# A change to a kernel

A Trainium2 kernel in raw Bass. Each change is traced through the code before it is run; then its result is given, and at the end why.

## The inputs

From the reference program:

~~~python
kernel_name = 'mk_adj_ffn_d1_adj_r2_e019e5'
_drawn_inputs = setup_inputs
def setup_inputs(seed: int=0):
    np.random.seed(seed)
    _w = jnp.asarray
    def _rec_inputs():
        import jax
        import jax.numpy as jnp
        _gk = jax.random.key(seed)
        x = -0.0005207 + 1.001 * jax.random.normal(jax.random.fold_in(_gk, 1), (8192, 128), jnp.float32)
        _a = jax.random.bernoulli(jax.random.fold_in(_gk, 2), 0.000488281, (8192, 8192))
        _a = jnp.logical_or(_a, jnp.swapaxes(_a, -1, -2))
        _a = jnp.logical_or(_a, jnp.eye(8192, dtype=bool))
        _af = _a.astype(jnp.float32)
        _af = _af * jax.random.uniform(jax.random.fold_in(_gk, 3), (8192, 8192), jnp.float32, 0.05, 1)
        adj = _af
        return (x, adj)
    x, adj = _rec_inputs()
    def _L0_gnn_setup():
        import jax, jax.numpy as jnp
        import numpy as np
        N = 4096
        F_IN = 128
        F_OUT = 128
        key = jax.random.key(seed)
        k1, k2, k3 = jax.random.split(key, 3)
        H = jax.random.normal(k1, (N, F_IN), dtype=jnp.float32)
        A_tilde = jax.random.uniform(k2, (N, N), dtype=jnp.float32)
        limit = np.sqrt(6.0 / (F_IN + F_OUT)).astype(np.float32)
        W = jax.random.uniform(k3, (F_IN, F_OUT), dtype=jnp.float32, minval=-limit, maxval=limit)
        return {'H': H, 'A_tilde': A_tilde, 'W': W}
    _L0_gnn_all = _L0_gnn_setup()
    _L0_gnn_in = {k: v for k, v in _L0_gnn_all.items() if k in ('W',)}
    del _L0_gnn_all
    def _L0_ffn_setup():
        import jax, jax.numpy as jnp
        import numpy as np
        B, K, D = (256, 16, 128)
        E = 32
        H = int(D * 0.25)
        key = jax.random.key(seed)
        ks = jax.random.split(key, 7)
        d_rs = D ** (-0.5)
        h_rs = H ** (-0.5)
        x = jax.random.normal(ks[0], (B, K, D), dtype=jnp.float32)
        router_w = jax.random.uniform(ks[1], (E, D), jnp.float32, -d_rs, d_rs)
        router_b = jax.random.uniform(ks[2], (E,), jnp.float32, -d_rs, d_rs)
        W1 = jax.random.uniform(ks[3], (E, D, H), jnp.float32, -h_rs, h_rs)
        b1 = jax.random.uniform(ks[4], (E, H), jnp.float32, -h_rs, h_rs)
        W2 = jax.random.uniform(ks[5], (E, H, D), jnp.float32, -d_rs, d_rs)
        b2 = jax.random.uniform(ks[6], (E, D), jnp.float32, -d_rs, d_rs)
        return {'x': x, 'router_w': router_w, 'router_b': router_b, 'W1': W1, 'b1': b1, 'W2': W2, 'b2': b2}
    _L0_ffn_all = _L0_ffn_setup()
    _L0_ffn_in = {k: v for k, v in _L0_ffn_all.items() if k in ('router_w', 'router_b', 'W1', 'b1', 'W2', 'b2')}
    del _L0_ffn_all
    return {'x': x, 'adj': adj, 'L0_gnn_W': _L0_gnn_in['W'], 'L0_ffn_router_w': _L0_ffn_in['router_w'], 'L0_ffn_router_b': _L0_ffn_in['router_b'], 'L0_ffn_W1': _L0_ffn_in['W1'], 'L0_ffn_b1': _L0_ffn_in['b1'], 'L0_ffn_W2': _L0_ffn_in['W2'], 'L0_ffn_b2': _L0_ffn_in['b2']}
def setup_inputs(seed=0):
    import zlib
    import numpy as np
    out = dict(_drawn_inputs(seed))
    spreads = {}
    factors = {'L0_ffn_b1': 4.286}
    for name, (base, spread) in spreads.items():
        noise = np.random.default_rng([zlib.crc32(name.encode()), seed]).standard_normal(out[name].shape)
        drawn = base * np.exp(spread * noise) if base else spread * noise
        out[name] = jnp.asarray(drawn.astype(out[name].dtype))
    for name, factor in factors.items():
        out[name] = (out[name] * factor).astype(out[name].dtype)
    return out
~~~

## The kernel

This version passes the check below.

~~~python
from contextlib import ExitStack
import concourse.bass as bass
from concourse import mybir
def gnn_ffn_kernel(nc, x, adj, gnn_w, router_w, router_b, w1, b1, w2, b2, out):
    F32, BF16 = mybir.dt.float32, mybir.dt.bfloat16
    ALU, ACT, AX = mybir.AluOpType, mybir.ActivationFunctionType, mybir.AxisListType
    N, D = x.shape
    E, _, HID = w1.shape
    P = 128
    SQ = 32
    A = B = P // SQ
    G = A * B
    ROWS = G * SQ
    STRIPS = N // ROWS
    TQ = 4
    QS = STRIPS // TQ
    HB = B // 2
    CW = HB * TQ * SQ
    KEEP = [4] * 4 + [3] * 7 + [2] * 5
    EC = P // HID
    SLICES = E // EC
    EPS = 1e-5
    BIG = 1e30
    RAW = 3
    SLOTS = 20
    SLOTS2 = 13
    BANKS1, BANKS2 = 5, 4
    ACT_GROUPS = 11
    LOOK = 10
    SLACK = 6
    LATE = 4
    def kept(s, t):
        return t <= s + KEEP[s]
    chunks1 = [(s, q, h) for s in range(STRIPS) for q in reversed(range(QS)) for h in range(2)]
    order2 = [s for s in reversed(range(STRIPS)) if not kept(s, STRIPS - 1)]
    chunks2 = [(s, q, h) for s in order2 for q in range(QS) if not kept(s, TQ * q + TQ - 1) for h in range(2)]
    chunks = chunks1 + chunks2
    def pieces_of(n):
        s, q, h = chunks[n]
        return [(s, t, h) for t in range(TQ * q, TQ * q + TQ) if kept(s, t) == (n < len(chunks1))]
    turned_order = [p for n in range(len(chunks)) for p in pieces_of(n)]
    landed = {p: i for i, p in enumerate(turned_order)}
    left = {s: [p for p in turned_order if p[0] == s and p[1] < s] for s in range(STRIPS)}
    column = {s: [(r, s, h) for r in range(s + 1) if kept(r, s) for h in range(2)] for s in range(STRIPS)}
    phase1 = [p for s in range(STRIPS) for p in left[s] + column[s]]
    phase2 = turned_order[len(phase1):]
    product = phase1 + phase2
    N1 = len(phase1)
    place = {p: i for i, p in enumerate(product)}
    def ends(part):
        found = {}
        for p in part:
            found[p[0]] = (found.get(p[0], (p,))[0], p)
        return found
    opens = {f for part in (phase1, phase2) for f, _ in ends(part).values()}
    done_1 = {s: place[l] + 1 for s, (_, l) in ends(phase1).items()}
    done_2 = {s: place[l] + 1 for s, (_, l) in ends(phase2).items()}
    closes = {l for part in (phase1, phase2) for _, l in ends(part).values()}
    before = {s: place[(left[s] + column[s])[max(0, len(left[s]) - LATE)]] for s in range(STRIPS)}
    slots = [("turned", k, len(product)) for k in range(SLOTS)]
    slots += [("g", s, before[s]) for s in range(0, STRIPS, 2)]
    slots += [("prod", s, done_1[s]) for s in range(0, STRIPS, 2)]
    slot_of, slot_free = {}, {}
    last = dict.fromkeys(slots, -1)
    reached = 0
    for i, p in enumerate(turned_order):
        while landed[product[reached]] < i:
            reached += 1
        free = [k for k in slots if place[p] < k[2] and (i < N1 or k[1] < SLOTS2)]
        k = min(free, key=lambda k: (0, k[2]) if last[k] < reached - SLACK else (1, last[k]))
        slot_of[p], slot_free[p] = k, last[k] + 1
        last[k] = place[p]
    saved_1 = {s: s + 1 for s in range(STRIPS)}
    saved_2 = {s: STRIPS + 1 + i for i, s in enumerate(order2)}
    save_at = {}
    for s in range(STRIPS):
        save_at.setdefault(max(t for t in range(STRIPS) if kept(s, t)) + 1, []).append(s)
    ffn = [s for s in range(STRIPS) if s not in order2] + order2
    start = [(len(phase2) - 1) * n // (STRIPS - 1) for n in range(STRIPS)]
    STEP = (0, 3, 5, 7, 9)
    for n, s in enumerate(ffn):
        assert s not in order2 or start[n] >= done_2[s] - 1 - N1
    steps_at = {}
    QUARTERS = 4
    for n in range(STRIPS):
        if 0 < n < STRIPS:
            steps_at.setdefault(start[n], []).append(("emit", n - 1))
        for k, d in enumerate(STEP[:4]):
            steps_at.setdefault(start[n] + d, []).append((("message", "flip", "route", "choose")[k], n))
        for c in range(QUARTERS):
            steps_at.setdefault(start[n] + STEP[4], []).append(("experts", n, c))
    end = len(phase2) - 1
    assert start[-1] == end and start[-2] + STEP[3] < end
    for i in [i for i in steps_at if i >= start[-2] + STEP[4]]:
        del steps_at[i]
    m, n = STRIPS - 2, STRIPS - 1
    steps_at[end] = [("message", n), ("experts", m, 0), ("experts", m, 1), ("flip", n), ("experts", m, 2),
                     ("route", n), ("experts", m, 3), ("choose", n), ("emit", m)]
    steps_at[end] += [("experts", n, c) for c in range(QUARTERS)] + [("emit", n)]
    steps_at[start[-2] + STEP[0]] = [("emit", m - 1), ("message", m)]
    TAIL = end + 1
    adj_v = adj.rearrange("(q g t r) c -> q t r g c", q=QS, g=G, t=TQ, r=SQ)
    x_v = x.rearrange("(q a b t r) f -> q t a r b f", q=QS, a=A, b=B, t=TQ, r=SQ)
    out_v = out.rearrange("(q a b t r) f -> q t a r b f", q=QS, a=A, b=B, t=TQ, r=SQ)
    ctx = ExitStack()
    with ctx:
        def sb(name, shape, dt=F32):
            return ctx.enter_context(nc.sbuf_tensor(name, shape, dt))
        def sem(name):
            return ctx.enter_context(nc.semaphore(name))
        raw = sb("raw", [P, RAW, G, CW])
        turned = sb("turned", [P, SLOTS, HB, ROWS])
        g = sb("g", [P, STRIPS, B, D])
        prod = sb("prod", [P, STRIPS, ROWS])
        rowscale = sb("rowscale", [P, STRIPS, B])
        root = sb("root", [P, B])
        part = sb("part", [P, 2, G, 2 * QS])
        part_q = sb("part_q", [P, G])
        ident = sb("ident", [P, P])
        quads = sb("quads", [P, A, SQ])
        eps = sb("eps", [P, 1])
        w_sb = sb("w_sb", [P, D])
        rw_nat = sb("rw_nat", [E, D])
        rw_t = sb("rw_t", [P, E])
        rb = sb("rb", [P, E])
        b1_nat = sb("b1_nat", [SLICES, P])
        b1_t = sb("b1_t", [P, SLICES])
        b2_sb = sb("b2_sb", [3 * E, D])
        b2_rest = sb("b2_rest", [3 * E, D])
        b2_part = sb("b2_part", [3 * E, 3, D], BF16)
        b2_sum = sb("b2_sum", [3 * E, D], BF16)
        off = sb("off", [E, E, HID], BF16)
        count = sb("count", [P, B, E])
        xs = sb("xs", [P, 2, B, D])
        stats = sb("stats", [P, B, 6])
        mv = sb("mv", [P, B, 2])
        rstd = sb("rstd", [P, 2, B])
        y_t1 = sb("y_t1", [P, B * P])
        best = sb("best", [P, B])
        first = sb("first", [P, B])
        def spare(k, at, size):
            return turned[:, SLOTS2 + k, :, :].rearrange("p b r -> p (b r)")[:, at:at + size]
        w1_sb = spare(0, 0, E * HID).rearrange("p (e h) -> p e h", e=E)
        w2_sb = spare(1, 0, SLICES * D).rearrange("p (c d) -> p c d", c=SLICES)
        hid = spare(2, 0, 2 * B * P).rearrange("p (k r) -> p k r", k=2)
        x1 = spare(3, 0, 2 * B * D).rearrange("p (k b d) -> p k b d", k=2, b=B)
        y_t = [y_t1[:, :], spare(4, 0, B * P)]
        y = spare(6, 0, B * D).rearrange("p (b d) -> p b d", b=B)
        hot_t = [spare(5, k * B * P // 2, B * P // 2).bitcast(BF16)[0:3 * E, :] for k in range(2)]
        logit, hit = (spare(4, B * P + k * B * E, B * E).rearrange("p (b e) -> p b e", b=B) for k in range(2))
        onehot = spare(5, B * P, 3 * B * E).rearrange("p (b k e) -> p b k e", b=B, k=3)
        def slot(p):
            kind, k, _ = slot_of[p]
            if kind == "turned":
                return turned[:, k, :, :]
            return prod[:, k:k + HB, :] if kind == "prod" else g[:, k:k + HB, :, :].rearrange("p k b d -> p k (b d)")
        banks = [ctx.enter_context(nc.psum_tensor(f"bank{i}", [P, 512], F32)) for i in range(8)]
        open_1, open_2 = banks[0:4] + banks[6:7], banks[0:4]
        pz = banks[4:6]
        po = banks[6]
        pm = banks[7]
        raw_in = [sem(f"raw_in{i}") for i in range(RAW)]
        raw_summed = sem("raw_summed")
        raw_by_act = sem("raw_by_act")
        piece_turned = sem("piece_turned")
        piece_used = sem("piece_used")
        prod_saved = sem("prod_saved")
        const_pool = sem("const_pool")
        const_dma = sem("const_dma")
        experts_in = sem("experts_in")
        const_turned = sem("const_turned")
        const_kept = sem("const_kept")
        x_in = [sem(f"x_in{i}") for i in range(2)]
        norm_var = sem("norm_var")
        norm_root = sem("norm_root")
        ln_ready = sem("ln_ready")
        ln_turned = sem("ln_turned")
        ln_t_kept = sem("ln_t_kept")
        xw_ready = sem("xw_ready")
        sums_part = sem("sums_part")
        sums_full = sem("sums_full")
        sums_root = sem("sums_root")
        g_ready = sem("g_ready")
        dve_chain = sem("dve_chain")
        b2_split = sem("b2_split")
        f_prod_turned = sem("f_prod_turned")
        f_msg = sem("f_msg")
        f_y = sem("f_y")
        f_y_turned = sem("f_y_turned")
        f_y_t = sem("f_y_t")
        f_logits = sem("f_logits")
        f_onehot = sem("f_onehot")
        f_hot_turned = sem("f_hot_turned")
        f_hot = sem("f_hot")
        f_z = sem("f_z")
        f_hid = sem("f_hid")
        f_o_part = sem("f_o_part")
        f_ffn_t = sem("f_ffn_t")
        f_out_turned = sem("f_out_turned")
        f_res = sem("f_res")
        stored = [sem(f"stored{i}") for i in range(2)]
        def as_read(bank):
            return bank[:, :].rearrange("p (a b r) -> p a b r", a=A, b=B)
        def by_share(v):
            return v.rearrange("p (b a r) -> p a b r", a=A, b=B)
        CONST_DMAS = 7
        CHUNK_IN = 16 * A
        block = ctx.enter_context(nc.Block())
        @block.sync
        def _(sp):
            for n, (s, q, h) in enumerate(chunks):
                if n >= RAW:
                    m = n - RAW
                    if pieces_of(m):
                        sp.wait_ge(piece_turned, landed[pieces_of(m)[-1]] + 1)
                    else:
                        sp.wait_ge(raw_summed, m + 1)
                    if m < len(chunks1):
                        sp.wait_ge(raw_by_act, ACT_GROUPS * (m + 1))
                for a in range(A):
                    col = (q * A + a) * 2 * CW + h * CW
                    sp.dma_start(raw[SQ * a:SQ * a + SQ, n % RAW, :, :],
                                 adj_v[s // TQ, s % TQ, :, :, col:col + CW]).then_inc(raw_in[n % RAW], 16)
        @block.gpsimd
        def _(pool):
            pool.memset(ident[:, :], 0.0).then_inc(const_pool, 1)
            pool.memset(quads[:, :, :], 0.0).then_inc(const_pool, 1)
            pool.memset(off[:, :, :], 0.0).then_inc(const_pool, 1)
            pool.memset(eps[:, :], EPS).then_inc(const_pool, 1)
            pool.wait_ge(const_pool, 4)
            pool.iota(count[:, :, :], pattern=[[0, B], [1, E]], base=-E, channel_multiplier=0,
                      allow_small_or_imprecise_dtypes=True).then_inc(const_pool, 1)
            pool.affine_select(out=ident[:, :], in_=ident[:, :], compare_op=ALU.not_equal, fill=1.0, base=0,
                               pattern=[[-1, P]], channel_multiplier=1).then_inc(const_pool, 1)
            pool.affine_select(out=off[:, :, :], in_=off[:, :, :], compare_op=ALU.is_equal, fill=-BIG, base=0,
                               pattern=[[1, E], [0, HID]], channel_multiplier=-1).then_inc(const_pool, 1)
            for a in range(A):
                pool.affine_select(out=quads[:, :, :], in_=quads[:, :, :], compare_op=ALU.not_equal, fill=1.0,
                                   base=-SQ * a, pattern=[[0, A], [-1, SQ]], channel_multiplier=1)\
                    .then_inc(const_pool, 1)
                pool.wait_ge(const_pool, 8 + a)
            def load_x(k, s):
                if 2 <= k < STRIPS + 2:
                    pool.wait_ge(ln_turned, k - 1)
                elif k >= 2:
                    pool.wait_ge(f_y, k - 1 - STRIPS)
                for a in range(A):
                    pool.dma_start(xs[SQ * a:SQ * a + SQ, k % 2, :, :], x_v[s // TQ, s % TQ, a])\
                        .then_inc(x_in[k % 2], 16)
            for s in range(STRIPS):
                load_x(s, s)
            load_x(STRIPS, ffn[0])
            pool.wait_ge(piece_used, N1)
            pool.dma_start(w1_sb, w1.rearrange("e d h -> d e h")).then_inc(experts_in, 16)
            pool.dma_start(w2_sb, w2.rearrange("(c e) h d -> (e h) c d", e=EC)).then_inc(experts_in, 16)
            for n in range(STRIPS):
                if n + 1 < STRIPS:
                    load_x(STRIPS + n + 1, ffn[n + 1])
                s = ffn[n]
                pool.wait_ge(f_res, n + 1)
                for a in range(A):
                    pool.dma_start(out_v[s // TQ, s % TQ, a], x1[SQ * a:SQ * a + SQ, n % 2, :, :])\
                        .then_inc(stored[n % 2], 16)
            for i in range(2):
                pool.wait_ge(stored[i], STRIPS // 2 * A * 16)
        @block.scalar
        def _(act):
            act.dma_start(w_sb[:, :], gnn_w).then_inc(const_dma, 16)
            act.dma_start(rw_nat[:, :], router_w).then_inc(const_dma, 16)
            act.dma_start(b1_nat[:, :], b1.rearrange("(c e) h -> c (e h)", e=EC)).then_inc(const_dma, 16)
            for k in range(3):
                act.dma_start(b2_sb[E * k:E * k + E, :], b2).then_inc(const_dma, 16)
            act.dma_start(rb[:, :], router_b.rearrange("(o e) -> o e", o=1).broadcast_to((P, E)))\
                .then_inc(const_dma, 16)
            act.wait_ge(const_turned, 1)
            nc.scalar.activation(rw_t[:, :], pm[:, 0:E], ACT.Copy)
            nc.scalar.activation(b1_t[:, :], pm[:, E:E + SLICES], ACT.Copy).then_inc(const_kept, 1)
            act.wait_ge(const_pool, 4)
            def norm_root_(k):
                act.wait_ge(norm_var, k + 1)
                if k >= 2:
                    act.wait_ge(ln_ready if k <= STRIPS else f_y,
                                k - 1 if k <= STRIPS else k - 1 - STRIPS)
                nc.scalar.activation(rstd[:, k % 2, :], mv[:, :, 1], ACT.Sqrt, bias=eps[:, 0:1])\
                    .then_inc(norm_root, 1)
            def turned_ln(s):
                act.wait_ge(ln_turned, s + 1)
                if s >= 1:
                    act.wait_ge(xw_ready, s)
                nc.scalar.activation(y_t[0], pz[0][:, :], ACT.Copy).then_inc(ln_t_kept, 1)
            def save(s):
                act.wait_ge(piece_used, done_1[s])
                nc.scalar.activation(by_share(prod[:, s, :]), as_read(open_1[s % BANKS1]), ACT.Copy).then_inc(prod_saved, 1)
            discard = [pm[:, i * CW:i * CW + CW] for i in range(2)]
            act.wait_ge(const_kept, 1)
            norm_root_(0)
            for n, (s, q, h) in enumerate(chunks1):
                act.wait_ge(raw_in[n % RAW], CHUNK_IN * (n // RAW + 1))
                if h == 0 and q == QS - 1 and s >= 2:
                    act.wait_ge(sums_part, s - 1)
                for i in range(ACT_GROUPS):
                    k = ACT_GROUPS * n + i
                    if k >= 2:
                        act.wait_ge(raw_by_act, k - 1)
                    nc.scalar.activation(discard[k % 2], raw[:, n % RAW, i, :], ACT.Copy,
                                         accum_out=part[:, s % 2, i, 2 * q + h:2 * q + h + 1])\
                        .then_inc(raw_by_act, 1)
                if h == 1 and q == QS - 1 and s + 1 < STRIPS:
                    norm_root_(s + 1)
                if h == 0 and q == 1:
                    turned_ln(s)
                    for r in save_at.get(s, []):
                        save(r)
                if h == 1 and q == 0:
                    act.wait_ge(sums_full, s + 1)
                    for a in range(A):
                        ins = nc.scalar.activation(root[SQ * a:SQ * a + SQ, :],
                                                   pz[0][SQ * a:SQ * a + SQ, B * a:B * a + B], ACT.Sqrt)
                    ins.then_inc(sums_root, 1)
            for r in save_at[STRIPS]:
                save(r)
            def message(n):
                s = ffn[n]
                act.wait_ge(f_prod_turned, n + 1)
                if n >= 2:
                    act.wait_ge(stored[n % 2], n // 2 * A * 16)
                for b in range(B):
                    ins = nc.scalar.activation(x1[:, n % 2, b, :], pm[:, b * D:b * D + D], ACT.Relu,
                                               scale=rowscale[:, s, b:b + 1])
                ins.then_inc(f_msg, 1)
                norm_root_(STRIPS + n)
            def flip(n):
                act.wait_ge(f_y_turned, n + 1)
                nc.scalar.activation(y_t[n % 2], pm[:, :], ACT.Copy).then_inc(f_y_t, 1)
            def choose(n):
                act.wait_ge(f_hot_turned, n + 1)
                nc.scalar.activation(hot_t[n % 2], pm[0:3 * E, :], ACT.Copy).then_inc(f_hot, 1)
            def experts(n, quarter):
                for c in range(2 * quarter, 2 * quarter + 2):
                    k = SLICES * n + c
                    act.wait_ge(f_z, k + 1)
                    if k >= 2:
                        act.wait_ge(f_o_part, k - 1)
                    nc.scalar.activation(hid[:, k % 2, :], pz[(c + 1) % 2][:, :], ACT.Relu, bias=b1_t[:, c:c + 1])\
                        .then_inc(f_hid, 1)
                if quarter == QUARTERS - 1:
                    act.wait_ge(f_o_part, SLICES * (n + 1))
                    nc.scalar.activation(prod[:, ffn[n], :], po[:, :], ACT.Relu).then_inc(f_ffn_t, 1)
            for i in range(TAIL):
                for what, *n in steps_at.get(i, []):
                    if what == "message":
                        message(*n)
                    elif what == "flip":
                        flip(*n)
                    elif what == "choose":
                        choose(*n)
                    elif what == "experts":
                        experts(*n)
        @block.vector
        def _(dve):
            links = [0]
            def chain(ins):
                links[0] += 1
                ins.then_inc(dve_chain, 1)
                dve.wait_ge(dve_chain, links[0])
            def layer_norm(k, src, dst, done):
                for b in range(B):
                    ins = nc.vector.bn_stats(stats[:, b, :], src[:, b, :])
                chain(ins)
                for b in range(B):
                    ins = nc.vector.bn_aggr(mv[:, b, :], stats[:, b, :])
                ins.then_inc(norm_var, 1)
                dve.wait_ge(norm_root, k + 1)
                chain(nc.vector.reciprocal(rstd[:, k % 2, :], rstd[:, k % 2, :]))
                for b in range(B):
                    ins = nc.vector.tensor_scalar(dst[:, b, :], src[:, b, :], mv[:, b, 0:1], rstd[:, k % 2, b:b + 1],
                                                  ALU.subtract, ALU.mult)
                ins.then_inc(done, 1)
            def norm_x(s):
                dve.wait_ge(x_in[s % 2], 64 * (s // 2 + 1))
                layer_norm(s, xs[:, s % 2, :, :], xs[:, s % 2, :, :], ln_ready)
            def turn(n):
                for p in pieces_of(n):
                    if slot_free[p] > 0:
                        dve.wait_ge(piece_used, slot_free[p])
                    src = raw[:, n % RAW, :, :].rearrange("p g (b t c) -> p g b t c", b=HB, t=TQ)
                    dst = slot(p).rearrange("p b (g r) -> p g b r", r=SQ)
                    nc.vector.transpose(dst, src[:, :, :, p[1] % TQ, :]).then_inc(piece_turned, 1)
            def finish_sums(s):
                dve.wait_ge(sums_root, s + 1)
                chain(nc.vector.reciprocal(rowscale[:, s, :], root[:, :]))
                dve.wait_ge(xw_ready, s + 1)
                nc.vector.tensor_tensor(g[:, s, :, :], pz[1][:, :].rearrange("p (b f) -> p b f", b=B),
                                        rowscale[:, s, :].unsqueeze(2).broadcast_to((P, B, D)),
                                        ALU.mult).then_inc(g_ready, 1)
            dve.wait_ge(const_dma, 16 * CONST_DMAS)
            chain(nc.vector.tensor_copy(b2_part[:, 0, :], b2_sb[:, :]))
            chain(nc.vector.tensor_tensor(b2_rest[:, :], b2_sb[:, :], b2_part[:, 0, :], ALU.subtract))
            chain(nc.vector.tensor_copy(b2_part[:, 1, :], b2_rest[:, :]))
            chain(nc.vector.tensor_tensor(b2_rest[:, :], b2_rest[:, :], b2_part[:, 1, :], ALU.subtract))
            chain(nc.vector.tensor_copy(b2_part[:, 2, :], b2_rest[:, :]))
            for k in range(3):
                ins = nc.vector.tensor_copy(b2_sum[E * k:E * k + E, :], b2_part[E * k:E * k + E, k, :])
            ins.then_inc(b2_split, 1)
            norm_x(0)
            for n, (s, q, h) in enumerate(chunks1):
                dve.wait_ge(raw_in[n % RAW], CHUNK_IN * (n // RAW + 1))
                nc.vector.tensor_reduce(part[:, s % 2, ACT_GROUPS:G, 2 * q + h], raw[:, n % RAW, ACT_GROUPS:G, :],
                                        AX.X, ALU.add).then_inc(raw_summed, 1)
                if h == 1 and q == 0:
                    dve.wait_ge(raw_summed, n + 1)
                    dve.wait_ge(raw_by_act, ACT_GROUPS * (n + 1))
                    if s >= 1:
                        dve.wait_ge(sums_full, s)
                    nc.vector.tensor_reduce(part_q[:, :], part[:, s % 2, :, :], AX.X, ALU.add)\
                        .then_inc(sums_part, 1)
                turn(n)
                if h == 1 and q == 0:
                    finish_sums(s)
                if h == 1 and q == QS - 1 and s + 1 < STRIPS:
                    norm_x(s + 1)
            def turn_chunk(n):
                dve.wait_ge(raw_in[n % RAW], CHUNK_IN * (n // RAW + 1))
                turn(n)
            def merge(s):
                dve.wait_ge(piece_used, done_2[s])
                dve.wait_ge(prod_saved, STRIPS)
                nc.vector.tensor_tensor(by_share(prod[:, s, :]), as_read(open_2[s % BANKS2]),
                                        by_share(prod[:, s, :]), ALU.add).then_inc(prod_saved, 1)
            def message(n):
                k = STRIPS + n
                dve.wait_ge(x_in[k % 2], 64 * (k // 2 + 1))
                dve.wait_ge(f_msg, n + 1)
                chain(nc.vector.tensor_tensor(x1[:, n % 2, :, :], xs[:, k % 2, :, :], x1[:, n % 2, :, :], ALU.add))
                if n >= 1:
                    dve.wait_ge(f_y_turned, n)
                layer_norm(k, x1[:, n % 2, :, :], y, f_y)
            def route(n):
                def wide(v):
                    return v.unsqueeze(2).broadcast_to((P, B, E))
                dve.wait_ge(f_logits, n + 1)
                chain(nc.vector.tensor_tensor(logit[:, :, :], pm[:, 0:B * E].rearrange("p (b e) -> p b e", b=B),
                                              rb[:, :].unsqueeze(1).broadcast_to((P, B, E)), ALU.add))
                chain(nc.vector.tensor_reduce(best[:, :], logit[:, :, :], AX.X, ALU.max))
                chain(nc.vector.tensor_tensor(hit[:, :, :], logit[:, :, :], wide(best[:, :]), ALU.is_equal))
                chain(nc.vector.tensor_tensor(hit[:, :, :], hit[:, :, :], count[:, :, :], ALU.mult))
                chain(nc.vector.tensor_reduce(first[:, :], hit[:, :, :], AX.X, ALU.min))
                if n >= 1:
                    dve.wait_ge(f_hot_turned, n)
                nc.vector.tensor_tensor(onehot, count[:, :, :].unsqueeze(2).broadcast_to((P, B, 3, E)),
                                        first[:, :].unsqueeze(2).unsqueeze(3).broadcast_to((P, B, 3, E)),
                                        ALU.is_equal)\
                    .then_inc(f_onehot, 1)
            def emit(n):
                dve.wait_ge(f_out_turned, n + 1)
                nc.vector.tensor_tensor(x1[:, n % 2, :, :], pz[0][:, :].rearrange("p (b f) -> p b f", b=B),
                                        x1[:, n % 2, :, :], ALU.add).then_inc(f_res, 1)
            todo = list(range(len(chunks1), len(chunks)))
            for i in range(TAIL):
                while todo and landed[pieces_of(todo[0])[-1]] - N1 < i + LOOK:
                    turn_chunk(todo.pop(0))
                if i < len(phase2) and phase2[i] in closes:
                    merge(phase2[i][0])
                for what, *n in steps_at.get(i, []):
                    if what == "message":
                        message(*n)
                    elif what == "route":
                        route(*n)
                    elif what == "emit":
                        emit(*n)
        @block.tensor
        def _(pe):
            pe.wait_ge(const_pool, 11)
            pe.wait_ge(const_dma, 16 * CONST_DMAS)
            nc.tensor.transpose(pm[:, 0:E], rw_nat[:, :], ident[0:E, 0:E])
            nc.tensor.transpose(pm[:, E:E + SLICES], b1_nat[:, :], ident[0:SLICES, 0:SLICES])\
                .then_inc(const_turned, 1)
            pe.wait_ge(const_kept, 1)
            def multiply(p):
                s, t, h = p
                pe.wait_ge(piece_turned, landed[p] + 1)
                if place[p] < N1:
                    bank = open_1[s % BANKS1]
                    if p in opens and s >= BANKS1:
                        pe.wait_ge(prod_saved, saved_1[s - BANKS1])
                else:
                    bank = open_2[s % BANKS2]
                    if p in opens:
                        earlier = [saved_2[r] for r in order2 if r % BANKS2 == s % BANKS2 and r > s]
                        pe.wait_ge(prod_saved, max(earlier, default=STRIPS))
                for b in range(HB):
                    ins = nc.tensor.matmul(bank[:, :], g[:, t, HB * h + b, :], slot(p)[:, b, :],
                                           start=(b == 0 and p in opens), stop=(b == HB - 1 and p in closes))
                ins.then_inc(piece_used, 1)
            def turn_ln(s):
                pe.wait_ge(ln_ready, s + 1)
                if s >= 1:
                    pe.wait_ge(sums_root, s)
                for b in range(B):
                    ins = nc.tensor.transpose(pz[0][:, b * P:b * P + P], xs[:, s % 2, b, :], ident[:, :])
                ins.then_inc(ln_turned, 1)
            def times_w(s):
                pe.wait_ge(ln_t_kept, s + 1)
                if s >= 1:
                    pe.wait_ge(g_ready, s)
                for b in range(B):
                    ins = nc.tensor.matmul(pz[1][:, b * D:b * D + D], y_t[0][:, b * P:b * P + P], w_sb[:, :],
                                           start=True, stop=True)
                ins.then_inc(xw_ready, 1)
            def sum_quads(s):
                pe.wait_ge(sums_part, s + 1)
                nc.tensor.matmul(pz[0][:, 0:G], quads[:, :, :], part_q[:, :], start=True, stop=True)\
                    .then_inc(sums_full, 1)
            turn_ln(0)
            for s in range(STRIPS):
                late = max(0, len(left[s]) - LATE)
                for p in left[s][:late]:
                    multiply(p)
                times_w(s)
                sum_quads(s)
                for p in left[s][late:]:
                    multiply(p)
                pe.wait_ge(g_ready, s + 1)
                for p in column[s]:
                    multiply(p)
                if s + 1 < STRIPS:
                    turn_ln(s + 1)
            def message(n):
                s = ffn[n]
                pe.wait_ge(prod_saved, saved_2.get(s, STRIPS))
                if n >= 1:
                    pe.wait_ge(f_hot, n)
                for b in range(B):
                    ins = nc.tensor.transpose(pm[:, b * D:b * D + D], prod[:, s, b * P:b * P + P], ident[:, :])
                ins.then_inc(f_prod_turned, 1)
            def flip(n):
                pe.wait_ge(f_y, n + 1)
                pe.wait_ge(f_msg, n + 1)
                for b in range(B):
                    ins = nc.tensor.transpose(pm[:, b * P:b * P + P], y[:, b, :], ident[:, :])
                ins.then_inc(f_y_turned, 1)
            def route(n):
                pe.wait_ge(f_y_t, n + 1)
                for b in range(B):
                    ins = nc.tensor.matmul(pm[:, b * E:b * E + E], y_t[n % 2][:, b * P:b * P + P], rw_t[:, :],
                                           start=True, stop=True)
                ins.then_inc(f_logits, 1)
            def choose(n):
                pe.wait_ge(f_onehot, n + 1)
                for b in range(B):
                    ins = nc.tensor.transpose(pm[0:3 * E, b * P:b * P + P], onehot[:, b, :, :], ident[:, :])
                ins.then_inc(f_hot_turned, 1)
            def experts(n, quarter):
                def hidden(c):
                    k = SLICES * n + c
                    if k == 0:
                        pe.wait_ge(experts_in, 32)
                    if c == 0:
                        pe.wait_ge(f_hot, n + 1)
                    if c == 1 and n >= 1:
                        pe.wait_ge(f_res, n)
                    if k >= 2:
                        pe.wait_ge(f_hid, k - 1)
                    bank = pz[(c + 1) % 2]
                    nc.tensor.matmul(bank[:, :], w1_sb[:, EC * c:EC * c + EC, :], y_t[n % 2],
                                     start=True, stop=False)
                    nc.tensor.matmul(bank[:, :], off[:, EC * c:EC * c + EC, :], hot_t[n % 2][0:E, :],
                                     start=False, stop=True).then_inc(f_z, 1)
                def output(c):
                    k = SLICES * n + c
                    if c == 0:
                        if n == 0:
                            pe.wait_ge(b2_split, 1)
                        else:
                            pe.wait_ge(f_ffn_t, n)
                        nc.tensor.matmul(po[:, :], b2_sum[:, :], hot_t[n % 2], start=True, stop=False)
                    pe.wait_ge(f_hid, k + 1)
                    nc.tensor.matmul(po[:, :], w2_sb[:, c, :], hid[:, k % 2, :], start=False,
                                     stop=(c == SLICES - 1)).then_inc(f_o_part, 1)
                for c in range(2 * quarter, 2 * quarter + 2):
                    hidden(c)
                    if c > 0:
                        output(c - 1)
                if quarter == QUARTERS - 1:
                    output(SLICES - 1)
            def emit(n):
                pe.wait_ge(f_ffn_t, n + 1)
                for b in range(B):
                    ins = nc.tensor.transpose(pz[0][:, b * P:b * P + P], prod[:, ffn[n], b * P:b * P + P], ident[:, :])
                ins.then_inc(f_out_turned, 1)
            for i in range(TAIL):
                if i < len(phase2):
                    multiply(phase2[i])
                for what, *n in steps_at.get(i, []):
                    {"message": message, "flip": flip, "route": route, "choose": choose,
                     "experts": experts, "emit": emit}[what](*n)
_INS = ["x", "adj", "L0_gnn_W", "L0_ffn_router_w", "L0_ffn_router_b", "L0_ffn_W1", "L0_ffn_b1", "L0_ffn_W2",
        "L0_ffn_b2"]
def kernel(**inputs):
    import numpy as np
    import concourse.bacc as bacc
    from concourse.bass_utils import run_bass_kernel_spmd
    nc = bacc.Bacc("TRN2", target_bir_lowering=False, num_devices=1)
    arrays, args = {}, []
    for name in _INS:
        a = np.ascontiguousarray(inputs[name])
        arrays[f"in_{name}"] = a
        args.append(nc.dram_tensor(f"in_{name}", a.shape, mybir.dt.from_np(a.dtype), kind="ExternalInput").ap())
    shape = arrays["in_x"].shape
    args.append(nc.dram_tensor("out_0", shape, mybir.dt.float32, kind="ExternalOutput").ap())
    gnn_ffn_kernel(nc, *args)
    r = run_bass_kernel_spmd(nc, [arrays], core_ids=[0])
    return r.results[0]["out_0"]
~~~

## The check

Each version is built for the chip and then run in the instruction-level simulator with its race detector on. The run must end, and the outputs must be finite and agree with the reference within bounds. A version can fail by a data race, a semaphore race, a deadlock, NaN or inf, wrong values, a read of memory that it has not written, or a refusal by the build. The simulator fills memory that was never written with NaN and refuses most reads of bytes that still belong to an earlier tile. The race detector takes semaphore waits and drains, with what follows from them, as order. Queue order serves between TensorE's matmuls and transposes, except in the row-tile case below; on another engine it does not order a compute instruction's write after an earlier compute instruction's read, whatever the distance. It also counts as data races, when nothing orders them, two engines on one PSUM bank and 32-partition quadrant, reads included; two matmuls from different row tiles of one tiling mode into one bank and quadrant; and two Pool instructions in which different Q7 cores both read or both write the same 16 partitions, the cores being counted from each operand's start partition. A wait on an engine's compute instruction covers its earlier compute instructions. Most reads of SBUF or PSUM bytes last written under another tensor's name are refused, padding included.

## Change 1, to the kernel above

~~~diff
--- before.py
+++ after.py
@@ -27,7 +27,7 @@
     BANKS1, BANKS2 = 5, 4
     ACT_GROUPS = 11
     LOOK = 10
-    SLACK = 6
+    SLACK = 2
     LATE = 4
     def kept(s, t):
         return t <= s + KEEP[s]
@@ -64,7 +64,7 @@
     last = dict.fromkeys(slots, -1)
     reached = 0
     for i, p in enumerate(turned_order):
-        while landed[product[reached]] < i:
+        while landed[product[reached]] < i and (i >= N1 or product[reached][1] < p[0]):
             reached += 1
         free = [k for k in slots if place[p] < k[2] and (i < N1 or k[1] < SLOTS2)]
         k = min(free, key=lambda k: (0, k[2]) if last[k] < reached - SLACK else (1, last[k]))
~~~

### Trace

1. Hunk 1: `SLACK = 6` becomes 2. It feeds only `last[k] < reached - SLACK`, so it alters `slot_of` and `slot_free`: which `turned`, `g` or `prod` slot a piece gets, and which `piece_used` value `turn` waits for. Hunk 2: in phase 1 `reached` now also stops at a product piece whose t is not below the strip being turned. No shape, bank, semaphore or increment changes.

2. Can the new table overwrite live bytes? `turn` waits `piece_used >= slot_free[p]`, which is `last[k] + 1`, and PE raises `piece_used` on the last matmul of a piece. That covers all earlier readers of the slot. The `g` and `prod` slots keep `place[p] < k[2]`: `g[s]` is written after `xw_ready` s+1, which follows every product before `before[s]`, and `save(s)` waits `done_1[s]`. Overwriting is closed by those lines for any table.

3. Can `min` see an empty list? Every "turned" slot has k[2] = len(product); 20 remain in phase 1 and 13 in phase 2. No.

4. Does phase 1 still progress? Products with t < s need `g_ready` up to s, which DVE raised before strip s. The last four pieces of `left[s]` sit behind `sum_quads(s)`, which needs `sums_part` from the chunk q=0, h=1. For s=2, chunk h=0 lands two of those late pieces, so `reached` is at most base+2 and a preferred slot has last < base. For s=3 only (3,2,0) is late and landed, and slack 2 excludes it too. For s >= 4 the four late pieces land in that last chunk, after `sums_part`. The preferred choice looks live; the fallback was not enumerated.

5. Phase 2. Unkept t counts for strips 12 down to 0 are 1, 2, 2, 3, 4, 5, 6, 7, 8, 8, 9, 10, 11, which sum to 76, so there are 152 pieces. `start[n]` = 151n//15 = 0, 10, 20, ..., 140, 151. Number the pieces r = 0..151. Product order equals turned order here, so at piece r `reached` = N1 + r.

6. Which slot does piece r get? All turned slots tie on k[2], so `min` returns the first one in list order with last < reached - 2. That excludes only the slots of pieces r-1 and r-2. From r = 2 on, every slot last used in phase 1 is also eligible (its last is at most N1-1, below N1+r-2 only from r=2: N1-1 < N1 holds). So from r = 2 the choice falls among slots 0, 1, 2. From r = 5 the rotation has period three: piece r reuses the slot of piece r-3. Piece 5 follows 2, piece 6 follows 3, piece 7 follows 4. The 13 slots do not help.

7. How far ahead does DVE turn? At i = 0: `while todo and landed[...] - N1 < i + LOOK`, with LOOK = 10. Chunks hold r = 0; 1; 2,3; 4,5; 6,7; 8,9; then 10..12. All through r = 9 are turned before any `steps_at[0]` work on DVE. Piece 7 waits `piece_used >= N1 + 5`, meaning the multiply of piece 4 is complete.

8. Can PE reach multiply 4 by then? PE at i=0 runs multiply 0 and `message(0)`: ffn[0] = 13, `prod_saved` >= 16, met by ACT's saves. Then multiplies 1, 2, 3. At i = 3 (STEP[1] = 3) it runs `flip(0)`, whose first line is `pe.wait_ge(f_y, n + 1)`, i.e. `f_y` >= 1. That comes before multiply 4.

9. Who raises `f_y`? Only DVE's `layer_norm(..., y, f_y)` in `message(0)`, listed in `steps_at[0]` and issued after the turning loop of i = 0. DVE is stopped inside that loop at piece 7, with `piece_used` at N1 + 4. PE waits for DVE and DVE for PE. ACT's `message(0)` and `norm_root_` raise neither of the two semaphores, and Pool and SP raise neither.

10. Does the same count leave slack 6 alive? There a reused slot has last at most r-7; piece 9 waits at most for piece 2, before `flip(0)` at step 3. This agrees with the passing version.

11. No access along this path is unordered; the engines simply stop. The cycle rests on fixed waits and is the same on every schedule, so a deadlock at the beginning of phase 2 is the forecast, ahead of any output comparison.

Verdict before the run: it deadlocks (chance of passing: 3 in 100).

### Result

The version deadlocked.

~~~text
DeadlockException: Deadlock detected!
simulate(): machine quiescent with 6 timeline(s) still parked — deadlock:
  Core 0: DVE waits for PE, PE waits for DVE.
  Core 0: DVE is stuck at I-6519 (StreamTranspose, kernel.py:388): piece_used (Sem106) is 364 and must be >= 365. PE I-8827 (Matmult, kernel.py:492) would add 1, but comes 6 instructions after I-8820, where PE is stuck; 147 more instructions would add to it.
  Core 0: PE is stuck at I-8820 (EventSemaphore, just before kernel.py:540): f_y (Sem129) is 0 and must be >= 1. DVE I-6544 (TensorScalarPtr, kernel.py:376) would add 1, but comes 18 instructions after I-6519, where DVE is stuck; 15 more instructions would add to it.
  Core 0: PL is stuck at I-1179 (DMACopy, kernel.py:262): f_res (Sem141) is 0 and must be >= 1. DVE I-6590 (TensorTensor, kernel.py:456) would add 1, but comes 44 instructions after I-6519, where DVE is stuck; 15 more instructions would add to it.
  Core 0: ACT is stuck at I-4511 (EventSemaphore, just before kernel.py:284): norm_var (Sem115) is 16 and must be >= 17. DVE I-6537 (BNStatsAggregate, kernel.py:371) would add 1, but comes 13 instructions after I-6519, where DVE is stuck; 15 more instructions would add to it.
  Core 0: SP is stuck at I-853 (DMACopy, kernel.py:222): piece_turned (Sem105) is 367 and must be >= 368. DVE I-6519 (StreamTranspose, kernel.py:388) would add 1, but DVE is stuck at it; 144 more instructions would add to it.
~~~

## Trying a fix

Steps 7 to 9 found it: N1 is 360, so DVE's I-6519 turns piece 7, whose `piece_used` 365 is piece 4's multiply, and PE's I-8820 is `flip(0)` awaiting `f_y`. Phase 2 needs a slack of at least LOOK - 1 - STEP[1] = 6; phase 1 may keep 2.

~~~diff
--- before.py
+++ after.py
@@ -68,5 +68,5 @@
             reached += 1
         free = [k for k in slots if place[p] < k[2] and (i < N1 or k[1] < SLOTS2)]
-        k = min(free, key=lambda k: (0, k[2]) if last[k] < reached - SLACK else (1, last[k]))
+        k = min(free, key=lambda k: (0, k[2]) if last[k] < reached - (SLACK if i < N1 else 6) else (1, last[k]))
         slot_of[p], slot_free[p] = k, last[k] + 1
         last[k] = place[p]
~~~

In phase 2 at most six of thirteen slots are excluded, so piece r waits at most for multiply r - 7. At step i DVE then needs multiply i + 2 at most: before `flip` at step 3, and before `choose` at step 7 when DVE stands at step 5. The phase 1 table is unchanged and the failing run got past it, with `piece_used` at 364. The remaining risk is a race report that the deadlock hid; the overwriting waits argue against one. Chance of passing: 93 in 100.

The patched version passed the check.

The run confirms a cure: phase 1 keeps slack 2 and the new `while` condition. The patched version was not run on a chip. It gives up slack 2 in phase 2. "at least LOOK - 1 - STEP[1] = 6" has the right number from the wrong step: `flip` needs only 5. `choose(1)` at step 17 sets 6, as piece 24, turned in round 15, may need at latest multiply 17. Untried: lowering `LOOK` to 6.

## Why change 1 failed

The deciding rule comes from the code: a look-ahead wait must not need a multiply that PE issues only after a step which waits for work that the turning engine issues after that look-ahead wait. Before the change, slack 6 kept seven slots rotating. A chip would hang too (not run); the Trainium skill's page on debugging hangs lists unsatisfiable semaphore waits as a cause.

The trace in hindsight. The forecast was right, and steps 6 to 9 decided it. The 76 unkept strip pairs, 152 pieces and `start` values also recount. Step 4 left one doubt open, "the fallback was not enumerated". The failing run settles it for progress, since `piece_used` went past 360, the phase 1 total. The patched version, with the same phase 1 table, then passed the whole check.

To carry over. When a change alters how buffer slots are chosen for an engine that runs ahead, recount the reuse distance against the look-ahead. Then check, at each step and not only the first, whether the consumer that must free the slot first waits for later work of that same engine.
